# A change to a kernel

A Trainium2 kernel in Tile. Each change is traced through the code before it is run; then its result is given, and at the end why.

## The inputs

From the reference program:

~~~python
kernel_name = 'mk_xattn_ffn_d1_seqx_r8_0ba293'
~~~

The reference program's inputs, by name, type and shape:

~~~text
x: float32 [32, 64, 512]
ctx_4096: float32 [32, 64, 512]
L0_xattn_Wq: float32 [64, 64]
L0_xattn_bq: float32 [64]
L0_xattn_Wk: float32 [64, 64]
L0_xattn_bk: float32 [64]
L0_xattn_Wv: float32 [64, 64]
L0_xattn_bv: float32 [64]
L0_xattn_Wo: float32 [64, 64]
L0_xattn_bo: float32 [64]
L0_ffn_gate_w: int32 [512, 1792]
L0_ffn_gate_z: int32 [4, 1792]
L0_ffn_gate_s: float32 [4, 1792]
L0_ffn_up_w: int32 [512, 1792]
L0_ffn_up_z: int32 [4, 1792]
L0_ffn_up_s: float32 [4, 1792]
L0_ffn_down_w: int32 [1792, 512]
L0_ffn_down_z: int32 [14, 512]
L0_ffn_down_s: float32 [14, 512]
~~~

## The kernel

This version passes the check below. Lines that stand in the diff are not repeated here, as marked.

~~~python
from contextlib import ExitStack
import concourse.bass as bass
import concourse.tile as tile
from concourse import mybir
from concourse.bass import ts
from concourse.masks import make_identity
from concourse._compat import with_exitstack
F32 = mybir.dt.float32
F32R = mybir.dt.float32r
I32 = mybir.dt.int32
U8 = mybir.dt.uint8
BF16 = mybir.dt.bfloat16
AF = mybir.ActivationFunctionType
ALU = mybir.AluOpType
AX = mybir.AxisListType
EPS = 1e-5
N_MAX = 3840.0
S_MIN, S_MAX = 2.0**-40, 2.0**40
@with_exitstack
def kernel_body(
    ctx: ExitStack,
    tc: tile.TileContext,
    x: bass.AP,
    ctx_4096: bass.AP,
    Wq: bass.AP,
    bq: bass.AP,
    Wk: bass.AP,
    bk: bass.AP,
    Wv: bass.AP,
    bv: bass.AP,
    Wo: bass.AP,
    bo: bass.AP,
    gate_w: bass.AP,
    gate_z: bass.AP,
    gate_s: bass.AP,
    up_w: bass.AP,
    up_z: bass.AP,
    up_s: bass.AP,
    down_w: bass.AP,
    down_z: bass.AP,
    down_s: bass.AP,
    out: bass.AP,
):
    nc = tc.nc
    B, D, L = x.shape
    I = gate_w.shape[1]
    P = 128
    NH, HD = 8, L // 8
    KT = L // P
    FC = I // P
    LC = L // P
    NPAIR = B // 2
    PB = 4
    NBLK = NPAIR // PB
    TB = PB * P
    LANES = 2
    SCALE = 1.0 / HD**0.5
    x_rows = x.rearrange("(n b) d l -> (b d) n l", b=2)
    c_rows = ctx_4096.rearrange("(n b) d l -> (b d) n l", b=2)
    o_rows = out.rearrange("(n b) d l -> (b d) n l", b=2)
    dram = ctx.enter_context(tc.tile_pool(name="dram", bufs=1, space=bass.MemoryType.DRAM))
    x1_dram = dram.tile([P, NPAIR, L], F32, name="x1_dram")
    z16_dram = dram.tile([2, FC * L], BF16, name="z16_dram")
    z8_dram = dram.tile([FC * L], U8, name="z8_dram")
    keep = ctx.enter_context(tc.tile_pool(name="keep", bufs=1))
    flag = keep.tile([1, 1], I32, tag="flag", name="flag")
# ... lines 67 to 80 stand in the diff
        rows = fast.enter_context(tc.tile_pool(name="rows", bufs=2))
        att = fast.enter_context(tc.tile_pool(name="att", bufs=LANES))
        blk = fast.enter_context(tc.tile_pool(name="blk", bufs=2))
        zeros = fast.enter_context(tc.tile_pool(name="zeros", bufs=1))
        xr, cr, hTh, hTl = {}, {}, {}, {}
        newest = {}
        def load_rows(p: int):
            xr[p] = rows.tile([P, L], F32, tag="x", name=f"x_{p}", bufs=6)
            nc.sync.dma_start(xr[p], x_rows[:, p, :])
        def load_context(p: int, att=att):
            cr[p] = att.tile([P, L], F32, tag="c", name=f"c_{p}")
            newest["SP"] = nc.sync.dma_start(cr[p], c_rows[:, p, :]).ins
        NS = KT * FC
# ... lines 94 to 157 stand in the diff
        def load_weights(at: int, n: int):
            c, fs = slice(at, at + n), slice(at // P, (at + n) // P)
            nc.gpsimd.dma_start(ng[:, :, c], gate_rows[:, :, c])
            nc.gpsimd.dma_start(nu[:, :, c], up_rows[:, :, c])
            nc.gpsimd.dma_start(nd[:, fs, :], down_rows[:, fs, :])
        def load_zeros(at: int, n: int):
            z16 = zeros.tile([P, 2, KT, CW], BF16, tag="z16", name=f"z16_{at}")
            z8 = zeros.tile([P, KT, CW], U8, tag="z8", name=f"z8_{at}")
            for m in range(2):
                nc.sync.dma_start(
                    z16[:, m, :, :n], z_rows[m, :, at : at + n].partition_broadcast(P)
                )
            nf = n // P
            zd = z8_dram[at // P * L : (at // P + nf) * L]
            nc.sync.dma_start(
                z8[:, :nf, :].rearrange("p f l -> p (f l)"), zd.partition_broadcast(P)
            )
            return z16, z8
        def weight_steps(zs):
            for i, (at, n) in enumerate(wide):
                if i:
                    zs = load_zeros(at, n)
                z16, z8 = zs
                for g in range(KT):
                    for m, dst in enumerate((ng, nu)):
                        piece = dst[:, g, at : at + n]
                        nc.gpsimd.tensor_tensor(
                            piece, piece.bitcast(F32), z16[:, m, g, :n], ALU.subtract
                        )
                        yield
                for i in range(n // P):
                    piece = nd[:, at // P + i, :]
# ... lines 190 to 230 stand in the diff
                            src[ts(b, D), c * P + h * HD : c * P + (h + 1) * HD],
                            proj(m, b),
# ... lines 233 to 332 stand in the diff
        def attention_steps(t: int):
            make_block(t)
            waiting = [attention(p) for p in range(t * PB, (t + 1) * PB)]
            active = []
            while active or waiting:
                if not active:
                    active = [waiting.pop(0) for _ in range(LANES)]
                for g in list(active):
                    if next(g, g) is g:
                        active.remove(g)
                yield
        h_hi, h_lo, y_sb = {}, {}, {}
        def gate_up(t: int, f: int):
            hi, lo = hTh[t], hTl[t]
            name = f"{t}_{f}"
            pg = ps_gu.tile([P, TB], F32, tag="gu", name=f"pg_{name}")
            pu = ps_gu.tile([P, TB], F32, tag="gu", name=f"pu_{name}")
            for g in range(KT):
                for m, acc, w in ((0, pg, ng), (1, pu, nu)):
                    for half in (hi, lo):
                        nc.tensor.matmul(
                            acc,
                            w[:, g, ts(f, P)],
                            half[:, g, :],
                            start=(g == 0 and half is hi),
                            stop=(g == KT - 1 and half is lo),
                            skip_group_check=True,
                        )
                    by = gu_scale(m, g, f)
                    if g < KT - 1:
                        nc.scalar.activation(acc, acc, AF.Copy, scale=by)
                    elif m == 0:
                        g_sb = hid.tile([P, TB], F32, tag="g", name=f"g_{name}", bufs=2)
                        nc.scalar.activation(g_sb, acc, AF.Silu, scale=by)
                    else:
                        h_sb = hid.tile([P, TB], F32, tag="h", name=f"h_{name}", bufs=2)
                        ins = nc.vector.scalar_tensor_tensor(
                            h_sb, acc, by, g_sb, ALU.mult, ALU.mult
                        )
                        newest["DVE"] = ins.ins
                        hh = hid.tile([P, TB], F32R, tag="hh", name=f"hh_{name}")
                        hl = hid.tile([P, TB], F32R, tag="hl", name=f"hl_{name}")
                        nc.gpsimd.tensor_copy(hh, h_sb)
                        ins = nc.gpsimd.tensor_tensor(hl, h_sb, hh.bitcast(F32), ALU.subtract)
                        newest["POOL"] = ins.ins
                        h_hi[t, f], h_lo[t, f] = hh, hl
                yield
        def down(t: int, f: int):
            for l in range(LC):
                if f == 0:
                    y_sb[t, l] = hid.tile([P, TB], F32, tag="y", name=f"y_{t}_{l}", bufs=2 * LC)
                y = y_sb[t, l]
                pd = ps_d.tile([P, TB], F32, tag="d", name=f"pd_{t}_{f}_{l}")
                w = nd[:, f, ts(l, P)]
                nc.tensor.matmul(pd, w, h_hi[t, f], start=True, stop=False)
                nc.tensor.matmul(pd, w, h_lo[t, f], start=False, stop=True)
                by = d_scale(f, l)
                if f == 0:
                    nc.scalar.activation(y, pd, AF.Copy, scale=by)
                else:
                    ins = nc.vector.scalar_tensor_tensor(y, pd, by, y, ALU.mult, ALU.add)
                    newest["DVE"] = ins.ins
                yield
        def finish(t: int):
            for i in range(PB):
                p = t * PB + i
                if t < NBLK - 1:
                    r = rows.tile([P, L], F32, tag="r", name=f"r_{p}")
                    nc.sync.dma_start(r, x1_dram[:, p, :])
                else:
                    r = xr[p]
                if i % 2 == 0:
                    py = ps_at.tile([P, 2, CW], F32, tag="at", name=f"py_{p}")
                for l in range(LC):
                    nc.tensor.transpose(py[:, i % 2, ts(l, P)], y_sb[t, l][:, ts(i, P)], ident)
                nc.vector.tensor_tensor(r, py[:, i % 2, :], r, ALU.add)
                nc.sync.dma_start(o_rows[:, p, :], r)
                if i % 2:
                    yield
        def check_bounds():
            ok = const.tile([P, 3], F32, tag="ok", name="ok")
            s_abs = const.tile([P, 3 * NS], F32, tag="s_abs", name="s_abs")
            s_2d = s_all.rearrange("p m n -> p (m n)")
            nc.vector.tensor_scalar(s_abs, s_2d, -1.0, None, ALU.mult)
            nc.vector.tensor_tensor(s_abs, s_abs, s_2d, ALU.max)
            s_ok = const.tile([P, 3 * NS], BF16, tag="s_ok", name="s_ok")
            nc.vector.tensor_scalar(s_ok, s_abs, S_MIN, None, ALU.is_ge)
            nc.vector.tensor_scalar(s_abs, s_abs, S_MAX, None, ALU.is_le)
            nc.vector.tensor_tensor(s_ok, s_ok, s_abs, ALU.mult)
# ... lines 422 to 428 stand in the diff
            nc.vector.tensor_tensor(z_ok[:, 2, :], z_nat[:, 2, :], z_8, ALU.is_equal)
            nc.vector.tensor_reduce(
# ... lines 431 to 440 stand in the diff
                next(steps, None)
# ... lines 442 to 483 stand in the diff
        ps_at = fast.enter_context(tc.tile_pool(name="ps_at", bufs=1, space=bass.MemoryType.PSUM))
        def gu_chain(first: int):
            for n in range(first, NBLK * FC, 2):
                yield from gate_up(*divmod(n, FC))
        def d_chain():
            for n in range(NBLK * FC):
                yield from down(*divmod(n, FC))
        lanes = [gu_chain(0), gu_chain(1)]
        downs = d_chain()
        attend, finishing, tops = iter(()), iter(()), top_steps()
        ROUNDS = 2 * FC
        LAG = 6
        done = object()
        for r in range(NBLK * ROUNDS + LAG):
            t, k = divmod(r, ROUNDS)
            if k == 0 and t + 1 < NBLK:
                attend = attention_steps(t + 1)
            if k == LAG and t > 0:
                finishing = finish(t - 1)
            next(lanes[0], done)
            if r >= 2:
                next(lanes[1], done)
            if r >= LAG:
                advance(downs, 2)
            with ExitStack() as behind:
                for ins in newest.values():
# ... lines 510 to 517 stand in the diff
            if r == 3 * ROUNDS + FC + LC:
                with tc.issue_after(newest["DVE"]):
                    check_bounds()
        for _ in finish(NBLK - 1):
            pass
    with tc.If(nc.values_load(flag, min_val=0, max_val=1) != 0), ExitStack() as slow:
        const = slow.enter_context(tc.tile_pool(name="f_const", bufs=1))
        work = slow.enter_context(tc.tile_pool(name="f_work", bufs=2))
        ps = slow.enter_context(
            tc.tile_pool(name="f_ps", bufs=2, space=bass.MemoryType.PSUM)
        )
        wg = const.tile([P, KT, I], F32, tag="wg", name="f_wg")
        wu = const.tile([P, KT, I], F32, tag="wu", name="f_wu")
        wd = const.tile([P, FC, L], F32, tag="wd", name="f_wd")
        def dequantise(dst: bass.AP, w: bass.AP, z: bass.AP, s: bass.AP, n: int, name: str):
            w_sb = work.tile([P, CW], I32, tag="w", name=f"f_w_{name}")
            z_sb = work.tile([P, CW], I32, tag="z", name=f"f_z_{name}")
            s_sb = work.tile([P, CW], F32, tag="s", name=f"f_s_{name}")
            nc.sync.dma_start(w_sb[:, :n], w)
            nc.sync.dma_start(z_sb[:, :n], z.partition_broadcast(P))
            nc.sync.dma_start(s_sb[:, :n], s.partition_broadcast(P))
            nc.vector.tensor_tensor(dst, w_sb[:, :n], z_sb[:, :n], ALU.subtract)
            nc.vector.tensor_tensor(dst, dst, s_sb[:, :n], ALU.mult)
        for at, n in wide:
            c = slice(at, at + n)
            for g in range(KT):
                dequantise(wg[:, g, c], gate_w[ts(g, P), c], gate_z[g, c], gate_s[g, c], n, f"g{g}{at}")
                dequantise(wu[:, g, c], up_w[ts(g, P), c], up_z[g, c], up_s[g, c], n, f"u{g}{at}")
        for f in range(FC):
            dequantise(wd[:, f, :], down_w[ts(f, P), :], down_z[f, :], down_s[f, :], L, f"d{f}")
        for p in range(NPAIR):
# ... lines 549 to 555 stand in the diff
            hT = work.tile([P, KT, P], F32, tag="hT", name=f"f_hT_{p}")
            nc.scalar.copy(hT, ph)
            h_sb = work.tile([P, FC, P], F32, tag="h", name=f"f_h_{p}")
            for f in range(FC):
                pg = ps.tile([P, 2, P], F32, tag="gu", name=f"f_gu_{p}_{f}")
                for m, w in enumerate((wg, wu)):
                    for k in range(KT):
                        nc.tensor.matmul(
                            pg[:, m, :], w[:, k, ts(f, P)], hT[:, k, :], start=(k == 0), stop=(k == KT - 1)
                        )
                g_sb = work.tile([P, P], F32, tag="g", name=f"f_g_{p}_{f}")
                nc.scalar.activation(g_sb, pg[:, 0, :], AF.Silu)
                nc.vector.tensor_tensor(h_sb[:, f, :], g_sb, pg[:, 1, :], ALU.mult)
            pd = ps.tile([P, L], F32, tag="pd", name=f"f_pd_{p}")
            for f in range(FC):
                nc.tensor.matmul(pd, h_sb[:, f, :], wd[:, f, :], start=(f == 0), stop=(f == FC - 1))
            nc.vector.tensor_tensor(xp, pd, xp, ALU.add)
            nc.sync.dma_start(o_rows[:, p, :], xp)
_INS = [
    "x",
    "ctx_4096",
    "L0_xattn_Wq",
    "L0_xattn_bq",
    "L0_xattn_Wk",
    "L0_xattn_bk",
    "L0_xattn_Wv",
    "L0_xattn_bv",
    "L0_xattn_Wo",
    "L0_xattn_bo",
    "L0_ffn_gate_w",
    "L0_ffn_gate_z",
    "L0_ffn_gate_s",
    "L0_ffn_up_w",
    "L0_ffn_up_z",
    "L0_ffn_up_s",
    "L0_ffn_down_w",
    "L0_ffn_down_z",
    "L0_ffn_down_s",
]
_OUTS = [((32, 64, 512), "float32")]
def kernel(**inputs):
    import numpy as _np
    import concourse.bacc as _bacc
    import concourse.tile as _tile
    from concourse import mybir as _mybir
    from concourse.bass_utils import run_bass_kernel_spmd as _run
    nc = _bacc.Bacc("TRN2", target_bir_lowering=False, num_devices=1)
    arrays, args = {}, []
    for name in _INS:
        a = _np.ascontiguousarray(inputs[name])
        arrays[f"in_{name}_dram"] = a
        args.append(
            nc.dram_tensor(
                f"in_{name}_dram", a.shape, _mybir.dt.from_np(a.dtype), kind="ExternalInput"
            ).ap()
        )
    for i, (shape, dtype) in enumerate(_OUTS):
        dt = _mybir.dt.from_np(_np.dtype(dtype))
        args.append(nc.dram_tensor(f"out_{i}_dram", shape, dt, kind="ExternalOutput").ap())
    with _tile.TileContext(nc) as tc:
        kernel_body(tc, *args)
    r = _run(nc, [arrays], core_ids=[0])
    got = tuple(r.results[0][f"out_{i}_dram"] for i in range(len(_OUTS)))
    return got[0]
~~~

## The check

Each version is built for the chip and then run in the instruction-level simulator with its race detector on. The run must end, and the outputs must be finite and agree with the reference within bounds. A version can fail by a data race, a semaphore race, a deadlock, NaN or inf, wrong values, a read of memory that it has not written, or a refusal by the build. The simulator fills memory that was never written with NaN and refuses most reads of bytes that still belong to an earlier tile. Tile gives a tile its slot at its first write; tiles of one tag take their slots in the order in which the code first writes them, while other ready work may be reordered; a deadlock over slots is found when the kernel is built.

## Change 1, to the kernel above

~~~diff
--- before.py
+++ after.py
@@ -67,14 +67,17 @@
     ident = keep.tile([P, P], F32, tag="ident", name="ident")
     nhalf = keep.tile([P, 1], F32, tag="nhalf", name="nhalf")
     small = ctx.enter_context(tc.tile_pool(name="small", bufs=2 * LANES))
-    def layernorm(dst: bass.AP, src: bass.AP, name: str):
+    def ln_stats(src: bass.AP, name: str):
         st = small.tile([P, nc.vector.BN_STATS_DIM], F32, tag="st", name=f"st_{name}")
         mv = small.tile([P, nc.vector.BN_AGGR_DIM], F32, tag="mv", name=f"mv_{name}")
         rs = small.tile([P, 1], F32, tag="rs", name=f"rs_{name}")
         nc.vector.bn_stats(st, src)
         nc.vector.bn_aggr(mv, st)
         nc.vector.tensor_scalar(rs, mv[:, 1:2], EPS, None, ALU.add)
-        nc.gpsimd.tensor_tensor(rs, rs, nhalf, ALU.pow)
+        return mv, rs
+    def ln_scale(rs: bass.AP):
+        return nc.gpsimd.tensor_tensor(rs, rs, nhalf, ALU.pow).ins
+    def ln_apply(dst: bass.AP, src: bass.AP, mv: bass.AP, rs: bass.AP):
         nc.vector.tensor_scalar(dst, src, mv[:, 0:1], rs, ALU.subtract, ALU.mult)
     with ExitStack() as fast:
         const = fast.enter_context(tc.tile_pool(name="const", bufs=1))
@@ -94,64 +97,87 @@
         z_nat = const.tile([NS, 3, P], I32, tag="z_nat", name="z_nat")
         z_16 = const.tile([NS, 2, P], BF16, tag="z_16", name="z_16")
         z_8 = const.tile([NS, P], U8, tag="z_8", name="z_8")
-        for m, z in enumerate((gate_z, up_z, down_z)):
-            nc.sync.dma_start(z_nat[:, m, :], z.rearrange("g (c p) -> (g c) p", p=P))
-        nc.gpsimd.tensor_copy(z_16, z_nat[:, 0:2, :])
-        nc.gpsimd.tensor_copy(z_8, z_nat[:, 2, :])
         z_rows = z16_dram.rearrange("m (g i) -> m g i", g=KT)
+        def zeros_to_dram():
+            nc.gpsimd.tensor_copy(z_16, z_nat[:, 0:2, :])
+            nc.gpsimd.tensor_copy(z_8, z_nat[:, 2, :])
+            nc.sync.dma_start(z16_dram.rearrange("m (q i) -> q m i", i=P), z_16)
+            nc.sync.dma_start(z8_dram.rearrange("(q i) -> q i", i=P), z_8)
         make_identity(nc, ident)
         nc.gpsimd.memset(nhalf, -0.5)
-        w_nat = att.tile([D, 5, D], F32, tag="v", name="w_nat")
-        for i, w in enumerate((Wk, Wv, Wq, Wo, Wk)):
-            nc.scalar.dma_start(w_nat[:, i, :], w)
-        bqk = const.tile([P, 2, D], F32, tag="bqk", name="bqk")
-        for i, bias in enumerate((bq, bk)):
-            nc.scalar.dma_start(bqk[:, i, :], bias.partition_broadcast(P))
-        bvo = const.tile([P, 2], F32, tag="bvo", name="bvo")
-        for i, bias in enumerate((bv, bo)):
-            for b in range(2):
-                nc.scalar.dma_start(bvo[ts(b, D), i : i + 1], bias.unsqueeze(1))
+        ones = const.tile([P, P], F32, tag="ones", name="ones")
+        nc.gpsimd.memset(ones, 1.0)
+        bias = const.tile([P, 2 * D + 2], F32, tag="bias", name="bias")
+        bqk = bias[:, : 2 * D].rearrange("p (m d) -> p m d", m=2)
+        bvo = bias[:, 2 * D :]
         CW = 512
         wide = [(c, min(CW, I - c)) for c in range(0, I, CW)]
         w_T = const.tile([P, 4, D], F32, tag="w_T", name="w_T")
         WK, WV, WQ, WO = range(4)
-        def projections():
+        def projection_loads():
+            w_nat = early.tile([D, 5, D], F32, tag="w_nat", name="w_nat")
+            b_nat = early.tile([1, 6, D], F32, tag="b_nat", name="b_nat")
+            for i, w in enumerate((Wk, Wv, Wq, Wo)):
+                nc.scalar.dma_start(w_nat[:, i, :], w)
+            for i, b in ((1, bk), (0, bq), (2, bv), (4, bo)):
+                nc.gpsimd.dma_start(b_nat[:, i, :], b.unsqueeze(0))
+            nc.gpsimd.tensor_copy(w_nat[:, 4, :], w_nat[:, 0, :])
+            for i in (2, 4):
+                nc.gpsimd.tensor_copy(b_nat[:, i + 1, :], b_nat[:, i, :])
+            return w_nat, b_nat
+        def projections(w_nat: bass.AP):
             pw = ps0.tile([P, 2, CW], F32, tag="s", name="pw")[:, 0, : 4 * D]
             for i in range(4):
                 nc.tensor.transpose(pw[:, ts(i, D)], w_nat[:, i : i + 2, :], ident[:D, :D])
             nc.vector.tensor_copy(w_T.rearrange("p m d -> p (m d)"), pw)
+        def biases(b_nat: bass.AP):
+            pb = ps0.tile([P, 2, CW], F32, tag="s", name="pb")
+            nc.tensor.matmul(
+                pb[:, 0, : 2 * D],
+                ones[0:1, :],
+                b_nat[:, 0:2, :].rearrange("o m d -> o (m d)"),
+                start=True,
+                stop=True,
+            )
+            for i in range(2):
+                nc.tensor.matmul(
+                    pb[:, 0, 2 * D + i : 2 * D + i + 1],
+                    b_nat[:, 2 * i + 2 : 2 * i + 4, :].rearrange("o m d -> o (m d)"),
+                    ones[0:1, 0:1],
+                    start=True,
+                    stop=True,
+                )
+            nc.scalar.copy(bias, pb[:, 0, : 2 * D + 2])
         def proj(m: int, b: int) -> bass.AP:
             return w_T[ts(b, D), (m - b) % 4, :]
         s_all = const.tile([P, 3, NS], F32, tag="s_all", name="s_all")
-        s_q = const.tile([P, 3, NS], F32, tag="s_q", name="s_q")
+        s_q = const.tile([P, 2, NS - FC], F32, tag="s_q", name="s_q")
         def scale_loads():
             s_nat = early.tile([NS, 3, P], F32, tag="s_nat", name="s_nat")
             for m, s in enumerate((gate_s, up_s, down_s)):
                 nc.sync.dma_start(s_nat[:, m, :], s.rearrange("g (c p) -> (g c) p", p=P))
             return s_nat
         def scales(s_nat: bass.AP):
-            s_inv = early.tile([P, 3, NS], F32, tag="s_inv", name="s_inv")
             pS = ps0.tile([P, 2, CW], F32, tag="s", name="pS")[:, 0, : 3 * NS]
             pS = pS.rearrange("p (m n) -> p m n", m=3)
             for m in range(3):
                 nc.tensor.transpose(pS[:, m, :], s_nat[:, m, :], ident[:NS, :NS])
-            nc.vector.tensor_copy(s_all, pS)
-            nc.vector.scalar_tensor_tensor(s_inv, s_all, 0.0, s_all, ALU.is_equal, ALU.add)
+            nc.scalar.copy(s_all, pS)
+        def quotients():
+            s_inv = early.tile([P, 2, NS - FC], F32, tag="s_inv", name="s_inv")
+            later = s_all[:, 0:2, FC:]
+            nc.vector.scalar_tensor_tensor(s_inv, later, 0.0, later, ALU.is_equal, ALU.add)
             nc.vector.reciprocal(s_inv, s_inv)
-            nc.vector.tensor_copy(s_q, s_all)
-            n = NS - FC
-            nc.vector.tensor_tensor(
-                s_q[:, 0:2, 0:n], s_all[:, 0:2, 0:n], s_inv[:, 0:2, FC:], ALU.mult
-            )
+            nc.vector.tensor_tensor(s_q, s_all[:, 0:2, : NS - FC], s_inv, ALU.mult)
         def gu_scale(m: int, g: int, f: int) -> bass.AP:
-            return s_q[:, m, g * FC + f : g * FC + f + 1]
+            n = g * FC + f
+            return (s_q if g < KT - 1 else s_all)[:, m, n : n + 1]
         def d_scale(f: int, l: int) -> bass.AP:
             return s_all[:, 2, f * LC + l : f * LC + l + 1]
         ng = const.tile([P, KT, I], F32R, tag="ng", name="ng")
         nu = const.tile([P, KT, I], F32R, tag="nu", name="nu")
         nd = const.tile([P, FC, L], F32R, tag="nd", name="nd")
-        n_steps = 2 * KT * len(wide) + FC
-        n_top = const.tile([P, n_steps], F32, tag="n_top", name="n_top")
+        n_sum = []
         gate_rows = gate_w.rearrange("(g p) i -> p g i", p=P)
         up_rows = up_w.rearrange("(g p) i -> p g i", p=P)
         down_rows = down_w.rearrange("(f p) l -> p f l", p=P)
@@ -190,41 +216,48 @@
                     nc.vector.tensor_tensor(piece, piece.bitcast(F32), z8[:, i, :], ALU.subtract)
                     yield
         def top_steps():
+            acc = zeros.tile([P, 2, KT, CW], BF16, tag="z16", name="squares")
+            square, total = acc[:, 0, 0:2, :], acc[:, 0, 2:4, :]
+            square = square.rearrange("p a b -> p (a b)").bitcast(F32)
+            total = total.rearrange("p a b -> p (a b)").bitcast(F32)
+            nc.gpsimd.memset(total, 0.0)
+            n_sum.append(total)
             pieces = [m[:, g, at : at + n] for at, n in wide for g in range(KT) for m in (ng, nu)]
             pieces += [nd[:, f, :] for f in range(FC)]
-            squares = zeros.tile([P, CW], BF16, tag="squares", name="squares")
-            for idx, piece in enumerate(pieces):
-                n = piece.shape[1]
-                nc.vector.tensor_tensor_reduce(
-                    squares[:, :n],
-                    piece.bitcast(F32),
-                    piece.bitcast(F32),
-                    scale=1.0,
-                    scalar=0.0,
-                    op0=ALU.mult,
-                    op1=ALU.max,
-                    accum_out=n_top[:, idx : idx + 1],
-                )
+            for piece in pieces:
+                n, piece = piece.shape[1], piece.bitcast(F32)
+                nc.gpsimd.tensor_tensor(square[:, :n], piece, piece, ALU.mult)
                 yield
-        def attention(p: int, att=att):
-            t, i = divmod(p, PB)
-            def banks(name: str):
-                ps, tag = (ps_at, "at") if t else (ps0, "s")
-                tile_ = ps.tile([P, 2, CW], F32, tag=tag, name=f"{name}_{p}")
-                return tile_[:, :, : KT * D].rearrange("p b (c d) -> p b c d", d=D)
-            in_order = lambda: tc.manual_schedule(engines={mybir.EngineType.PE})
-            all_quarters = [(c, b, h) for c in range(KT) for b in range(2) for h in range(2)]
-            if p not in cr:
-                load_context(p, att)
-            c_sb = cr[p]
-            if p >= LANES and p + PB < NPAIR:
-                load_rows(p + PB)
-            xn = att.tile([P, L], F32, tag="xn", name=f"xn_{p}")
-            layernorm(xn, xr[p], f"a{p}")
-            yield
-            def heads(src: bass.AP, m: int, name: str, tag: str):
-                pp = banks(f"p{name}")
-                with in_order():
+                nc.gpsimd.tensor_tensor(total[:, :n], total[:, :n], square[:, :n], ALU.add)
+                yield
+        all_quarters = [(c, b, h) for c in range(KT) for b in range(2) for h in range(2)]
+        class Attention:
+            def __init__(self, p: int, att=att):
+                self.p, self.att = p, att
+                self.t, self.i = divmod(p, PB)
+                if p not in cr:
+                    load_context(p, att)
+                if p >= LANES and p + PB < NPAIR:
+                    load_rows(p + PB)
+            def tile(self, name: str, shape: list, tag: str):
+                return self.att.tile(shape, F32, tag=tag, name=f"{name}_{self.p}")
+            def banks(self, name: str):
+                ps, tag = (ps_at, "at") if self.t else (ps0, "s")
+                return ps.tile([P, 2, CW], F32, tag=tag, name=f"{name}_{self.p}")
+            def quarters(self, name: str):
+                return self.banks(name)[:, :, : KT * D].rearrange("p b (c d) -> p b c d", d=D)
+            def in_order(self):
+                return tc.manual_schedule(engines={mybir.EngineType.PE})
+            def stats(self):
+                self.mv, self.rs = ln_stats(xr[self.p], f"a{self.p}")
+            def scale(self):
+                ln_scale(self.rs)
+            def apply(self):
+                self.xn = self.tile("xn", [P, L], "xn")
+                ln_apply(self.xn, xr[self.p], self.mv, self.rs)
+            def heads(self, src: bass.AP, m: int, name: str):
+                pp = self.quarters(name)
+                with self.in_order():
                     for c, b, h in all_quarters:
                         nc.tensor.matmul(
                             pp[ts(h, HD), b, c, :],
@@ -233,100 +266,134 @@
                             start=True,
                             stop=True,
                         )
-                dst = att.tile([P, 2, KT, D], F32, tag=tag, name=f"{name}_{p}")
-                bias = bqk[:, int(m == WK), :]
-                bias = bias.unsqueeze(1).unsqueeze(1).to_broadcast([P, 2, KT, D])
-                nc.vector.tensor_tensor(dst, pp, bias, ALU.add)
+                return pp
+            def with_bias(self, pp: bass.AP, m: int, name: str, tag: str):
+                dst = self.tile(name, [P, 2, KT, D], tag)
+                b = bqk[:, m, :].unsqueeze(1).unsqueeze(1).to_broadcast([P, 2, KT, D])
+                nc.vector.tensor_tensor(dst, pp, b, ALU.add)
                 return dst
-            kT = heads(c_sb, WK, "kT", "k_eT")
-            yield
-            pv = banks("pv")
-            c_heads = c_sb.rearrange("p (c h k) -> p c h k", h=2, k=HD)
-            with in_order():
-                for h in range(2):
-                    for b in range(2):
+            def k(self):
+                self.pk = self.heads(cr[self.p], WK, "pk")
+            def k_out(self):
+                self.kT = self.with_bias(self.pk, 1, "kT", "k_eT")
+            def q(self):
+                self.pq = self.heads(self.xn, WQ, "pq")
+            def q_out(self):
+                self.qT = self.with_bias(self.pq, 0, "qT", "q_e")
+            def v(self):
+                self.pv = self.quarters("pv")
+                c_heads = cr[self.p].rearrange("p (c h k) -> p c h k", h=2, k=HD)
+                with self.in_order():
+                    for h in range(2):
+                        for b in range(2):
+                            nc.tensor.matmul(
+                                self.pv[ts(h, D), b, :, :],
+                                proj(WV, b),
+                                c_heads[ts(b, D), :, h, :],
+                                start=True,
+                                stop=True,
+                            )
+            def v_out(self):
+                self.vv = self.tile("v", [P, 2, KT, HD], "v")
+                nc.scalar.activation(self.vv, self.pv, AF.Identity, bias=bvo[:, 0:1])
+            def scores(self):
+                self.pss = self.quarters("pss")
+                with self.in_order():
+                    for c, b, h in all_quarters:
                         nc.tensor.matmul(
-                            pv[ts(h, D), b, :, :],
-                            proj(WV, b),
-                            c_heads[ts(b, D), :, h, :],
+                            self.pss[ts(b, D), h, c, :],
+                            self.qT[ts(h, HD), b, c, :],
+                            self.kT[ts(h, HD), b, c, :],
                             start=True,
                             stop=True,
                         )
-            v = att.tile([P, 2, KT, HD], F32, tag="v", name=f"v_{p}")
-            nc.scalar.activation(v, pv, AF.Identity, bias=bvo[:, 0:1])
-            yield
-            qT = heads(xn, WQ, "qT", "q_e")
-            yield
-            pss = banks("pss")
-            with in_order():
-                for c, b, h in all_quarters:
-                    nc.tensor.matmul(
-                        pss[ts(b, D), h, c, :],
-                        qT[ts(h, HD), b, c, :],
-                        kT[ts(h, HD), b, c, :],
-                        start=True,
-                        stop=True,
+            def highest(self):
+                self.mx = small.tile([P, 2, KT], F32, tag="mx", name=f"mx_{self.p}")
+                nc.vector.tensor_reduce(self.mx, self.pss, AX.X, ALU.max)
+            def less(self):
+                self.e = self.tile("e", [P, NH, D], "q_e")
+                nc.vector.tensor_tensor(
+                    self.e.rearrange("p (c h) e -> p h c e", h=2),
+                    self.pss,
+                    self.mx.unsqueeze(3).to_broadcast([P, 2, KT, D]),
+                    ALU.subtract,
+                )
+            def exp(self):
+                nc.scalar.activation(self.e, self.e, AF.Exp, scale=SCALE)
+            def sums(self):
+                self.sm = small.tile([P, NH], F32, tag="sm", name=f"sm_{self.p}")
+                nc.vector.tensor_reduce(self.sm, self.e, AX.X, ALU.add)
+                nc.vector.reciprocal(self.sm, self.sm)
+            def divide(self):
+                by = self.sm.unsqueeze(2).to_broadcast([P, NH, D])
+                nc.gpsimd.tensor_tensor(self.e, self.e, by, ALU.mult)
+            def turn(self):
+                self.pe = self.quarters("pe")
+                with self.in_order():
+                    for c, b, h in all_quarters:
+                        nc.tensor.matmul(
+                            self.pe[ts(h, D), b, c, :],
+                            self.e[ts(b, D), 2 * c + h, :],
+                            proj(WO, b),
+                            start=True,
+                            stop=True,
+                        )
+            def turn_out(self):
+                self.eT = self.tile("eT", [P, 2, KT, D], "k_eT")
+                nc.scalar.copy(self.eT, self.pe)
+            def weigh(self):
+                self.po = self.quarters("po")
+                with self.in_order():
+                    for c, b, h in all_quarters:
+                        nc.tensor.matmul(
+                            self.po[ts(b, D), h, c, :],
+                            self.eT[ts(h, D), b, c, :],
+                            self.vv[ts(h, D), b, c, :],
+                            start=True,
+                            stop=True,
+                        )
+            def residual(self):
+                x_heads = xr[self.p].rearrange("p (c h k) -> p h c k", h=2, k=HD)
+                for h in range(2):
+                    x_h = x_heads[:, h, :, :]
+                    nc.vector.scalar_tensor_tensor(
+                        x_h, self.po[:, h, :, :], bvo[:, 1:2], x_h, ALU.add, ALU.add
                     )
-            mx = small.tile([P, 2, KT], F32, tag="mx", name=f"mx_{p}")
-            sm = small.tile([P, NH], F32, tag="sm", name=f"sm_{p}")
-            e_sb = att.tile([P, NH, D], F32, tag="q_e", name=f"e_{p}")
-            nc.vector.tensor_reduce(mx, pss, AX.X, ALU.max)
-            nc.vector.tensor_tensor(
-                e_sb.rearrange("p (c h) e -> p h c e", h=2),
-                pss,
-                mx.unsqueeze(3).to_broadcast([P, 2, KT, D]),
-                ALU.subtract,
-            )
-            nc.scalar.activation(e_sb, e_sb, AF.Exp, scale=SCALE)
-            yield
-            nc.vector.tensor_reduce(sm, e_sb, AX.X, ALU.add)
-            nc.vector.reciprocal(sm, sm)
-            nc.gpsimd.tensor_tensor(
-                e_sb, e_sb, sm.unsqueeze(2).to_broadcast([P, NH, D]), ALU.mult
-            )
-            yield
-            pe = banks("pe")
-            with in_order():
-                for c, b, h in all_quarters:
-                    nc.tensor.matmul(
-                        pe[ts(h, D), b, c, :],
-                        e_sb[ts(b, D), 2 * c + h, :],
-                        proj(WO, b),
-                        start=True,
-                        stop=True,
-                    )
-            eT = att.tile([P, 2, KT, D], F32, tag="k_eT", name=f"eT_{p}")
-            nc.scalar.copy(eT, pe)
-            yield
-            po = banks("po")
-            with in_order():
-                for c, b, h in all_quarters:
-                    nc.tensor.matmul(
-                        po[ts(b, D), h, c, :],
-                        eT[ts(h, D), b, c, :],
-                        v[ts(h, D), b, c, :],
-                        start=True,
-                        stop=True,
-                    )
-            x_heads = xr[p].rearrange("p (c h k) -> p h c k", h=2, k=HD)
-            for h in range(2):
-                x_h = x_heads[:, h, :, :]
-                nc.vector.scalar_tensor_tensor(
-                    x_h, po[:, h, :, :], bvo[:, 1:2], x_h, ALU.add, ALU.add
-                )
-            nc.sync.dma_start(x1_dram[:, p, :], xr[p])
-            xn2 = att.tile([P, L], F32, tag="xn", name=f"xn2_{p}")
-            layernorm(xn2, xr[p], f"f{p}")
-            yield
-            ps, tag = (ps_at, "at") if t else (ps0, "s")
-            ph = ps.tile([P, 2, CW], F32, tag=tag, name=f"ph_{p}")[:, 0, :]
-            ph = ph.rearrange("p (c d) -> p c d", d=P)
-            for c in range(KT):
-                nc.tensor.transpose(ph[:, c, :], xn2[:, ts(c, P)], ident)
-            hi, lo = hTh[t][:, :, ts(i, P)], hTl[t][:, :, ts(i, P)]
-            nc.scalar.copy(hi, ph)
-            ins = nc.vector.tensor_tensor(lo, ph, hi.bitcast(F32), ALU.subtract)
-            newest["DVE"] = ins.ins
+                nc.sync.dma_start(x1_dram[:, self.p, :], xr[self.p])
+            def stats2(self):
+                self.mv, self.rs = ln_stats(xr[self.p], f"f{self.p}")
+            def scale2(self):
+                newest["POOL"] = ln_scale(self.rs)
+            def apply2(self):
+                self.xn2 = self.tile("xn2", [P, L], "xn")
+                ln_apply(self.xn2, xr[self.p], self.mv, self.rs)
+            def flip(self):
+                self.ph = self.banks("ph")[:, 0, :].rearrange("p (c d) -> p c d", d=P)
+                for c in range(KT):
+                    nc.tensor.transpose(self.ph[:, c, :], self.xn2[:, ts(c, P)], ident)
+            def high(self):
+                nc.scalar.copy(hTh[self.t][:, :, ts(self.i, P)], self.ph)
+            def low(self):
+                hi, lo = (h[self.t][:, :, ts(self.i, P)] for h in (hTh, hTl))
+                ins = nc.vector.tensor_tensor(lo, self.ph, hi.bitcast(F32), ALU.subtract)
+                newest["DVE"] = ins.ins
+        SEGMENTS = (
+            "stats scale apply",
+            "k k_out",
+            "v v_out",
+            "q q_out",
+            "scores highest less exp",
+            "sums divide",
+            "turn turn_out",
+            "weigh residual stats2 scale2 apply2",
+            "flip high low",
+        )
+        def attention(p: int):
+            pair = Attention(p)
+            for segment in SEGMENTS:
+                for step in segment.split():
+                    getattr(pair, step)()
+                yield
         def make_block(t: int):
             hTh[t] = blk.tile([P, KT, TB], F32R, tag="hTh", name=f"hTh_{t}")
             hTl[t] = blk.tile([P, KT, TB], F32R, tag="hTl", name=f"hTl_{t}")
@@ -422,7 +489,7 @@
             nc.vector.memset(ok, 1.0)
             nc.vector.tensor_reduce(ok[:, 0:1], s_ok, AX.X, ALU.min)
             top = const.tile([P, 1], F32, tag="top", name="top")
-            nc.vector.tensor_reduce(top, n_top, AX.X, ALU.max)
+            nc.vector.tensor_reduce(top, n_sum[0], AX.X, ALU.max)
             nc.vector.tensor_scalar(ok[:, 1:2], top, N_MAX**2, None, ALU.is_le)
             z_ok = const.tile([NS, 3, P], BF16, tag="z_ok", name="z_ok")
             nc.vector.tensor_tensor(z_ok[:, 0:2, :], z_nat[:, 0:2, :], z_16, ALU.is_equal)
@@ -431,10 +498,8 @@
                 ok[:NS, 2:3], z_ok.rearrange("p m n -> p (m n)"), AX.X, ALU.min
             )
             nc.vector.tensor_reduce(top, ok, AX.X, ALU.min)
-            ones = const.tile([P, 1], F32, tag="ones", name="ones")
-            nc.vector.memset(ones, 1.0)
             p_ok = ps_at.tile([P, 2, CW], F32, tag="at", name="p_ok")[0:1, 0, 0:1]
-            nc.tensor.matmul(p_ok, top, ones, start=True, stop=True)
+            nc.tensor.matmul(p_ok, top, ones[:, 0:1], start=True, stop=True)
             nc.vector.tensor_scalar(flag, p_ok, float(P), None, ALU.not_equal)
         def advance(steps, n: int = 1):
             for _ in range(n):
@@ -442,42 +507,56 @@
         def chain(*gens):
             for g in gens:
                 yield from g
+        START = """
+            0.stats 0.scale 1.stats projections 0.apply 1.scale biases 2.stats 0.k 1.apply
+            2.scale 0.q 3.stats 1.k 0.k_out 3.scale 0.q_out weights 1.q 2.apply 1.k_out 0.scores
+            1.q_out 2.k 3.apply zeros 0.highest 2.q 2.k_out 0.less 1.scores 2.q_out 0.exp 3.k
+            1.highest 1.less 3.q 3.k_out 1.exp 2.scores 0.sums 3.q_out 0.v 2.highest 3.scores
+            2.less 0.v_out 1.sums 1.v 2.exp 0.divide 3.highest 2.v 1.v_out 3.less 1.divide
+            2.sums 0.turn 3.exp integers 2.v_out 3.sums 1.turn 0.turn_out 2.divide 3.v
+            1.turn_out 3.divide 0.weigh 3.v_out 2.turn integers 0.residual 0.stats2 1.weigh
+            2.turn_out integers 3.turn 1.residual 1.stats2 0.scale2 2.weigh integers 3.turn_out
+            0.apply2 scales 1.scale2 3.weigh 2.residual 2.stats2 integers 0.flip integers
+            3.residual 3.stats2 0.high 2.scale2 integers 1.apply2 2.apply2 1.flip quotients
+            3.scale2 integers 2.flip 1.high 3.apply2 0.low 2.high 3.flip 1.low 2.low 3.high
+            3.low
+        """
         with (
             tc.tile_pool(name="early", bufs=1) as early,
             tc.tile_pool(name="att0", bufs=PB - LANES) as att0,
             tc.tile_pool(name="ps0", bufs=4, space=bass.MemoryType.PSUM) as ps0,
-            tc.manual_schedule(engines={mybir.EngineType.PE, mybir.EngineType.Pool}),
+            tc.manual_schedule(),
         ):
+            w_nat, b_nat = projection_loads()
             for p in range(PB):
                 load_rows(p)
                 load_context(p, att if p < LANES else att0)
-            nc.sync.dma_start(z16_dram.rearrange("m (q i) -> q m i", i=P), z_16)
-            nc.sync.dma_start(z8_dram.rearrange("(q i) -> q i", i=P), z_8)
-            weights = weight_steps(load_zeros(*wide[0]))
+            for m, z in enumerate((gate_z, up_z, down_z)):
+                nc.sync.dma_start(z_nat[:, m, :], z.rearrange("g (c p) -> (g c) p", p=P))
             s_nat = scale_loads()
-            for p in range(PB, PB + LANES):
-                load_rows(p)
             make_block(0)
-            projections()
-            pairs = [attention(p, att if p < LANES else att0) for p in range(PB)]
-            one, two = (0, 1), (2, 3)
-            def step(pairs_of: tuple):
-                for p in pairs_of:
-                    next(pairs[p], None)
-            step(one)
-            load_weights(*wide[0])
-            step(two)
-            for part in wide[1:]:
-                load_weights(*part)
-            for lanes in one, one, one, one, two:
-                step(lanes)
-            scales(s_nat)
-            early = 2 * KT + 1
-            for lanes in two, one, two, one, two, one, two, two, one, two, two, one, two:
-                step(lanes)
-                early = early and early - 1
-                if early:
-                    advance(weights)
+            pairs = [Attention(p, att if p < LANES else att0) for p in range(PB)]
+            for step in START.split():
+                if step[0].isdigit():
+                    getattr(pairs[int(step[0])], step[2:])()
+                elif step == "weights":
+                    load_weights(*wide[0])
+                elif step == "zeros":
+                    zeros_to_dram()
+                    weights = weight_steps(load_zeros(*wide[0]))
+                    for part in wide[1:]:
+                        load_weights(*part)
+                    for p in range(PB, PB + LANES):
+                        load_rows(p)
+                elif step == "integers":
+                    next(weights)
+                else:
+                    {
+                        "projections": lambda: projections(w_nat),
+                        "biases": lambda: biases(b_nat),
+                        "scales": lambda: scales(s_nat),
+                        "quotients": quotients,
+                    }[step]()
         hid = fast.enter_context(tc.tile_pool(name="hid", bufs=3))
         ps_gu = fast.enter_context(tc.tile_pool(name="ps_gu", bufs=4, space=bass.MemoryType.PSUM))
         ps_d = fast.enter_context(tc.tile_pool(name="ps_d", bufs=2, space=bass.MemoryType.PSUM))
@@ -510,8 +589,8 @@
                     behind.enter_context(tc.issue_after(ins))
                 if r < ROUNDS:
                     advance(weights, 2 if r < 4 else 1 + r % 2)
-                elif r % 2 or t == NBLK - 1:
-                    advance(tops)
+                else:
+                    advance(tops, 1 + (r % 4 == 3))
                 advance(finishing)
             if k % 4 != 3:
                 advance(attend)
@@ -549,7 +628,9 @@
             xp = work.tile([P, L], F32, tag="x", name=f"f_x_{p}")
             nc.sync.dma_start(xp, x1_dram[:, p, :])
             xn = work.tile([P, L], F32, tag="xn", name=f"f_xn_{p}")
-            layernorm(xn, xp, f"s{p}")
+            mv, rs = ln_stats(xp, f"s{p}")
+            ln_scale(rs)
+            ln_apply(xn, xp, mv, rs)
             ph = ps.tile([P, KT, P], F32, tag="ph", name=f"f_ph_{p}")
             for c in range(KT):
                 nc.tensor.transpose(ph[:, c, :], xn[:, ts(c, P)], ident)
~~~

### Trace

1. The diff, in its order.
 - layernorm is split into `ln_stats`, `ln_scale` and `ln_apply` (tags st, mv, rs).
 - `z_nat` loads move into the start block, and the casts plus DRAM stores move into `zeros_to_dram`.
 - `w_nat` moves from att tag "v" to `early`. `b_nat` is new there, biases go through `ones` matmuls into `bias`, and `s_q` shrinks.
 - `top_steps` moves to Pool, with a sum held in the "z16" tag.
 - `attention` becomes class `Attention`, whose `__init__` calls `load_context` and `load_rows`.
 - The bounds check reads `n_sum[0]` and `ones[:, 0:1]`.
 - The start block uses the `START` order and `tc.manual_schedule()` with no engine list.
 - The `tops` pacing changes, and the slow path calls the three layernorm parts.

2. Layernorm parts. Is any rs used before its pow? Pair 0 runs stats, scale, apply. Pair 3 runs `3.stats`, `3.scale`, `3.apply`. The second round has `1.scale2` before `1.apply2` and `3.scale2` before `3.apply2`. Tag rs has four slots for four pairs, and each pair's apply comes before the stats2 that takes a slot again. This closes.

3. Biases. `b_nat` slots 1, 0, 2 and 4 are written by DMA, and 3 and 5 by the Pool copies, so all six are written. `pb[:, 0, :128]` takes the broadcast of bq, bk, in the order that `with_bias(..., 1)` for K and `0` for Q expects. Columns 128 and 129 take bv and bo, each doubled over 128 partitions. Every group has start and stop and accumulates nothing, so clearing bits in the shared bank loses no data. The Trainium skill's PSUM page says `first_mm` clears bits, not data. `scalar.copy` reads 130 columns, all written.

4. Scales. `s_q` is [P, 2, NS-FC], with entry n = s[n]/s[n+FC]. `gu_scale` uses it only for g < KT-1, so n < NS-FC, and the last g takes `s_all`. The product telescopes as before. `scales` comes before `quotients`, and both come before the first `gate_up`.

5. PSUM tag "s": four tiles of two banks each, eight banks. Open tiles along START: after `1.k`: pk0, pq0, pk1 (3). After `2.q`: pss0, pk2, pq2 (3). After `3.scores`: pss2, pv0, pss3 (3). After `3.flip`: ph1, ph2, ph3 (3). Under strict rotation, tile n needs tile n-4 closed: pss1 (9) needs pq1 (5), read at `1.q_out` earlier. ph2 (29) needs pS (25), read inside `scales`. No cycle is found here.

6. Tags of att and att0, two slots each. e_0 (`0.less`) needs qT_0 free: `0.scores` comes earlier. e_3 (`3.less`) follows `3.scores`. eT_0 needs kT_0 free, also after `0.scores`. xn2_0 needs xn_0 free, after `0.q`. All close.

7. Tag "x", `bufs=6`. Which loads are written, and in what order? The start block first runs `load_rows(p)` for p = 0..3: x_0, x_1, x_2, x_3 take four slots. Then `pairs = [Attention(p, ...) for p in range(PB)]` runs the constructors at once. In the old version these lines stood in a generator and ran at its first `next`. The condition is `if p >= LANES and p + PB < NPAIR: load_rows(p + PB)`.
 - p = 0, 1: no load.
 - p = 2: 6 < 16, so x_6 takes slot five.
 - p = 3: 7 < 16, so x_7 takes slot six.

 All six slots are now held, before the first START word.

8. The START word `zeros` then runs `for p in range(PB, PB + LANES): load_rows(p)`, which writes x_4 and x_5. x_4 needs a freed slot. Who could free one? x_0 is read by `0.stats`, `0.apply`, `0.residual`, its store `nc.sync.dma_start(x1_dram[:, self.p, :], xr[self.p])`, `0.stats2` and `0.apply2`. The words from `0.residual` on stand well after `zeros`. x_1, x_2 and x_3 are the same, later still. x_6 and x_7 are read only in block 1.

9. Can the later store overtake the waiting load? Both are on `nc.sync`. The old code had `tc.manual_schedule(engines={mybir.EngineType.PE, mybir.EngineType.Pool})`, which left SP free to be reordered: a row load without a slot could stand aside while the store of x_0 went first. The new code has `tc.manual_schedule()`. Read as every engine, SP keeps the written order: x_4's load, then x_5's, then the store of x_0. x_4's load waits for the release of x_0, and that release waits for the store behind it on SP. The cycle closes on every schedule. Had the constructor loads come after x_4 and x_5, x_6 would meet the same wait ahead of the store.

10. `top_steps`: z16 is 8 KiB per partition, and square and total are 2 KiB each as 512 fp32 and do not overlap. Is total written before it is read? `memset(total, 0.0)` comes at the first step, long before the check. Pool reads and writes only SBUF here. Incomplete coverage would leave a smaller finite sum, not unwritten bytes. The z16 slot is free once the weight steps are done. This closes.

11. Weights: START has eight `integers` words, all after `zeros`, the same eight steps as before (`early` going 9 down to 1). The zero stores come before the broadcast loads, over tracked DRAM tiles. This closes.

12. Weighing. Values, operands and PSUM hold up. The "x" tag does not: six tiles are held, a seventh is requested on SP, and the only instructions that release a slot include a store queued behind it. The one uncertainty is whether an empty `manual_schedule()` covers SP; the plain reading says it does. The forecast is a slot deadlock found at build time.

Verdict before the run: it deadlocks (chance of passing: 19 in 100).

### Result

The version deadlocked.

~~~text
DeadlockException: Deadlock detected!
Tile x_4_350 (needed by I-351, InstDMACopy from kernel.py::92) is waiting for a slot of tag 'x' of pool 'rows' (bufs=6); all of that tag's slots are held by x_0_125, x_1_129, x_2_133, x_3_137, x_6_150, x_7_152.
Tile c_8_2155 (needed by I-2156, InstDMACopy from kernel.py::95) is waiting for a slot of tag 'c' of pool 'att' (bufs=2); all of that tag's slots are held by c_6_1458, c_7_1471.
Tile z16_1536_1649 (needed by I-1651, InstDMACopy from kernel.py::193) is waiting for a slot of tag 'z16' of pool 'zeros' (bufs=1); all of that tag's slots are held by z16_1024_1272.
If the tiles on a line above must be live at the same time, raise bufs= for their tag or give some of them another tag.
  line 696, in kernel: with _tile.TileContext(nc) as tc:
~~~

## Trying a fix

Steps 7 to 9 found this fault. I-351 for x_4_350 finds x_0_125 to x_3_137 plus x_6_150 and x_7_152 in all six slots of tag x; x_0's store follows on SP. The early constructor loads must move behind START, after the releases.

~~~diff
--- before.py
+++ after.py
@@ -238,5 +238,5 @@
                 if p not in cr:
                     load_context(p, att)
-                if p >= LANES and p + PB < NPAIR:
+                if p >= PB and p + PB < NPAIR:
                     load_rows(p + PB)
             def tile(self, name: str, shape: list, tag: str):
@@ -558,4 +558,6 @@
                         "quotients": quotients,
                     }[step]()
+            for p in range(PB + LANES, 2 * PB):
+                load_rows(p)
         hid = fast.enter_context(tc.tile_pool(name="hid", bufs=3))
         ps_gu = fast.enter_context(tc.tile_pool(name="ps_gu", bufs=4, space=bass.MemoryType.PSUM))
~~~

Tag x now takes x_0 to x_5 in its six slots, and x_6 and x_7 are requested only after every use of x_0 and x_1, their stores included. Later constructors continue with x_8. The c and z16 waits look like consequences, since block 1 and work issued behind it need x_4. The remaining risk is a second fault hidden by the deadlock, in the bias matmuls or the fully manual order; the printed counts close. Chance of passing: 83 in 100.

The patched version passed the check.

The pass confirms that the eager loads of x_6 and x_7 caused the deadlock; the patched version was not run on a chip. The patch cures the fault for the check and gives up only those loads' early place. The first try's "must move behind START" is too strong: `load_rows(6)` could follow `0.apply2` and `load_rows(7)` `1.apply2`, inside START. Raising `bufs=6` to 8 is another place, if space allows. Neither was tested.

## Why change 1 failed

A load that waits for a slot may not stand ahead of the store that frees it on a queue whose order is fixed. The rule comes from the slot count, the written order and the message. Before the change, x_6 and x_7 were requested at the pairs' first `next`, after x_4 and x_5, and the manual schedule named only PE and Pool, so a store could pass a waiting load on SP.

On a chip. The build stops while the instructions are being ordered, so no program exists and nothing reaches a chip.

The trace in hindsight. The forecast was right. Steps 7 to 9 decided it, and the six holders in step 7 match the message name for name. Step 9 rested on a reading, that an empty `manual_schedule()` covers SP. The results fit it, but no message states it. The closing sentence of step 9, on x_6 directly after x_5, was not run. The patched version also writes x_6 after x_5, inside the manually scheduled block, but behind the stores of x_0 and x_1.

To carry over. When generators that load tiles lazily become objects whose constructors load them, and the block's engine order is fixed by hand, count the slots of each tag in the new write order. Then check that no load waiting for a slot stands ahead of the store that frees it on the same queue.
